# A change to a kernel

A Trainium2 kernel in raw Bass. Each change is traced through the code before it is run; then its result is given, and at the end why.

## The inputs

From the reference program:

~~~python
kernel_name = 'mk_gnn_preln_d4_gnn_r8_bb3ce4'
~~~

The reference program's inputs, by name, type and shape:

~~~text
x: float32 [6250, 64]
src: int32 [206250]
dst: int32 [206250]
edge_type_8: int32 [206250]
edge_weight: float32 [206250]
L0_gnn_W: float32 [64, 64]
L0_gnn_att_src: float32 [4, 16]
L0_gnn_att_dst: float32 [4, 16]
L0_gnn_bias: float32 [64]
L0_gnn_gamma: float32 [64]
L0_gnn_beta: float32 [64]
L1_gnn_weight: float32 [64, 64]
L1_gnn_bias: float32 [64]
L2_gnn_W: float32 [64, 64]
L2_gnn_b: float32 [64]
L3_gnn_basis1: float32 [4, 64, 64]
L3_gnn_comp1: float32 [8, 4]
L3_gnn_root1: float32 [64, 64]
L3_gnn_bias1: float32 [64]
L3_gnn_basis2: float32 [4, 64, 64]
L3_gnn_comp2: float32 [8, 4]
L3_gnn_root2: float32 [64, 64]
L3_gnn_bias2: float32 [64]
~~~

## The kernel

This version passes the check below. Parts that the changes do not touch are left out, as marked.

~~~python
import concourse.bass as bass
from concourse import mybir
from contextlib import ExitStack
NODES = 6250
EDGES = 206250
DIM = 64
HEADS = 4
CH = DIM // HEADS
RELS = 8
BASES = 4
SLOPE = 0.2
EPS = 1e-5
P = 128
WINDOWS = -(-NODES // P)
TAIL = NODES - (WINDOWS - 1) * P
ROWS = WINDOWS * P
COLS = -(-EDGES // P)
LASTW = WINDOWS - 1
PADNODE = ROWS - 1
assert PADNODE >= NODES
CHUNK = 7
CHUNKS = WINDOWS // CHUNK
assert CHUNK * CHUNKS == WINDOWS
HALVES = (slice(0, 4 * CHUNK), slice(4 * CHUNK, WINDOWS))
PARTS = 3
WIDE = DIM + 2 * HEADS
TW = 3 * WIDE
BIG = 1e30
RANGE = 80.0
NJ = 37
KEYS = 4 * WINDOWS
CPW = WINDOWS + 1
COLV = WINDOWS + 3
GS = (10, 8, 8, 8, 8, 8)
G0 = (0, 10, 18, 26, 34, 42)
# ... lines 36 to 42 stand in the diff
REC = 5
EW = REC * COLV
PADKEY = -1.0e6
STOP = 4
def ring_before(j, ring):
    if j >= ring:
        return True, j - ring
    return False, max(i for i in range(NJ) if i % ring == j % ring)
def is_zero(dx):
    return isinstance(dx, int) and dx == 0
def gnn_stack(nc, x, src, dst, etype, eweight, w0, att_src, att_dst, bias0, gamma0, beta0, w1t, b1, w2t, b2,
              basis1, comp1, root1, bias1, basis2, comp2, root2, bias2, out):
    f32, i32, bf16 = mybir.dt.float32, mybir.dt.int32, mybir.dt.bfloat16
    ALU, ACT, AX = mybir.AluOpType, mybir.ActivationFunctionType, mybir.AxisListType
    t0 = nc.dram_tensor("rows_l0", (ROWS, WIDE), f32, kind="Internal").ap()
    td = nc.dram_tensor("rows_dst", (ROWS, 8), f32, kind="Internal").ap()
    th = [None] + [nc.dram_tensor(f"rows_h{n}", (ROWS, DIM), f32, kind="Internal").ap() for n in range(1, 5)]
    codes = nc.dram_tensor("codes", (WINDOWS, 2, CPW, P), bf16, kind="Internal").ap()
    ctx = ExitStack()
    with ctx:
        def sb(name, shape, dt=f32):
            return ctx.enter_context(nc.sbuf_tensor(name, shape, dt))
# ... lines 65 to 127 left out
        class Carve:
            def __init__(self, at=0):
                self.at = at
            def take(self, n, dt=f32):
                size = n * (2 if dt is bf16 else 4)
                size = -(-size // 32) * 32
                a = self.at
                self.at += size
                assert self.at <= ARENA, self.at
                v = arena[:, a // 4:(a + size) // 4]
                if dt is not f32:
                    v = v.bitcast(dt)
                return v[:, 0:n]
# ... lines 141 to 146 left out
        Wrest = at_first[:, 896 + WCOLS:896 + WCOLS + (WCOLS - WSTART[3])]
        Wterm = Wrest[:, RELS * DIM:2 * RELS * DIM].rearrange("p (r o) -> p r o", r=RELS)
        W0 = Wall[:, 0:WIDE]
        Wr = Wall[:, WSTART[3]:].rearrange("p (n r o) -> p n r o", n=2, r=RELS + 1)
        HTN = 2 * CHUNK * 2 * P
        hT_first = ewB[:, 0:HTN // 2].bitcast(bf16).rearrange("p (a w b n) -> p a w b n", a=2, w=CHUNK, b=2)
        hT_later = arena[:, 0:HTN // 2].bitcast(bf16).rearrange("p (a w b n) -> p a w b n", a=2, w=CHUNK, b=2)
        cv = Carve()
        ECOLS = COLS + NJ
        gkey, w2 = cv.take(ECOLS), cv.take(ECOLS)
        tg32 = cv.take(ECOLS, bf16)
        rec_at = cv.at
        rec = cv.take(ECOLS * REC, bf16)
        rec3 = rec.rearrange("p (j f) -> p j f", f=REC)
        raw_at = cv.at
        E = cv.take(NJ * (EW + 4), bf16).rearrange("p (j c) -> p j c", j=NJ)
        cv.at = max(cv.at, raw_at + 3 * 6464)
        small_at = cv.at
        OK = Hp[:, :, :].rearrange("p w c -> p (w c)")[:, 0:NJ * KEYS].rearrange("p (j k) -> p j k", k=KEYS)
        CU = at_first[:, 0:(NJ - 1) * KEYS // 2].bitcast(bf16).rearrange("p (j k) -> p j k", k=KEYS)
        OS = tmp[:, :, :].rearrange("p w c -> p (w c)")[:, 0:NJ * P // 2].bitcast(bf16).rearrange(
            "p (j n) -> p j n", n=P)
# ... lines 169 to 174 stand in the diff
        kbase = cv.take(1)
        pbase = cv.take(4)
        pstep = cv.take(4)
        cdS = cv.take(3 * CPW, bf16).rearrange("p (t c) -> p t c", t=3)
        cb = cv.take(CPW, bf16)
        tcode = cv.take(2 * P, bf16)
        rc = Carve(raw_at)
        srcI, dstI, typI = (rc.take(COLS, i32) for _ in range(3))
        rc = Carve(rec_at)
        dstB_i, dstB = rc.take(COLS, i32), rc.take(COLS)
        rc = Carve(small_at)
        ewraw = rc.take(COLS)
        rc = Carve()
        OC = rc.take(WINDOWS * MC * P, bf16)[0:32].rearrange("p (w c) -> p w c", w=WINDOWS)
        fl = rc.take(4 * WINDOWS, bf16)[0:32].rearrange("p (t w) -> p t w", t=4)
        fs, fe, fz = (rc.take(4 * WINDOWS)[0:32].rearrange("p (t w) -> p t w", t=4) for _ in range(3))
        f1, f2, f3, f4 = (rc.take(WINDOWS)[0:32] for _ in range(4))
        cnt_junk = rc.take(WINDOWS * CPW, bf16)
        cv = Carve()
        BC = [cv.take(2 * GS[0] * P, bf16) for _ in range(3)]
        OT = [cv.take(2 * GS[0] * P, bf16) for _ in range(3)]
        OD = [cv.take(GS[0] * P, bf16).rearrange("p (k n) -> p k n", n=P) for _ in range(3)]
# ... lines 197 to 209 left out
        cv = Carve()
# ... lines 211 to 220 left out
        cv = Carve()
# ... lines 222 to 235 left out
        cv = Carve(2 * HTN)
# ... lines 237 to 246 left out
        late_at = cv.at
# ... lines 248 to 266 left out
        s_held, s_table, s_begin, s_out = sem("s_held"), sem("s_table"), sem("s_begin"), sem("s_out")
# ... lines 268 to 270 left out
        k_exp, k_perm, k_code, k_ew, k_cd = (sem(n) for n in ("k_exp", "k_perm", "k_code", "k_ew", "k_cd"))
# ... lines 272 to 297 left out
        def _(sp):
# ... lines 299 to 302 left out
            sp.dma_start(dstB_i, dst[0:1, :].to_broadcast((P, COLS))).then_inc(s_dstrow, 16)
# ... lines 304 to 307 left out
            for n, v in enumerate((bias0, gamma0, beta0, b1, b2, bias1, bias2)):
                sp.dma_start(rows[:, n, :], v.rearrange("(a c) -> a c", a=1).to_broadcast((P, DIM))).then_inc(s_wts3, 16)
            for n, (b, c, rt) in enumerate(((basis1, comp1, root1), (basis2, comp2, root2))):
# ... lines 311 to 313 left out
                sp.dma_start(comp[:, n, :, :].rearrange("p r b -> p (r b)"),
                             c.rearrange("r b -> (r b)").rearrange("(a c) -> a c", a=1)
                             .to_broadcast((P, RELS * BASES))).then_inc(s_wts3, 16)
            with sp.Fori(0, WINDOWS) as d:
# ... lines 318 to 325 left out
            with sp.If(runs > 1):
                for to, of in ((qrel.bitcast(i32), src), (qI[0], dst), (qI[1], etype), (qew, eweight)):
                    sp.dma_start(to, of).then_inc(q_load, 16)
            sp.wait_ge(s_t0, 2)
            sp.dma_start(td.rearrange("(w p) c -> p w c", p=P), dtab[:, :, :]).then_inc(s_table, 16)
            def load_codes(order, both, at):
                sp.wait_ge(s_begin, at + 1)
                with sp.Fori(0, WINDOWS) as d:
                    for g in range(NG):
# ... lines 335 to 338 left out
                        of = codes[bass.ds(d, 1), 0:2 if both else 1, G0[g]:G0[g] + GS[g], :]
                        m = (2 if both else 1) * GS[g] * P
                        sp.dma_start(to[:, 0:m].rearrange("p (t c) -> p t c", t=2 if both else 1),
                                     of.rearrange("o t k n -> o t (k n)")
                                     .to_broadcast((P, 2 if both else 1, GS[g] * P))).then_inc(f_bc[g % 3], 16)
# ... lines 344 to 358 left out
        def _(pool):
            pool.iota(iota_i[:, :], [[1, 3 * P]], base=0, channel_multiplier=0).then_inc(s_const, 1)
            pool.iota(pidx_i[:, :], [[1, 1]], base=0, channel_multiplier=1).then_inc(s_const, 1)
            pool.memset(ident[:, :], 0.0).then_inc(s_pool, 1)
            pool.memset(ones[:, :], 1.0).then_inc(s_const, 1)
            pool.memset(onesb[:, :], 1.0).then_inc(s_const, 1)
            pool.memset(epsc[:, :], EPS).then_inc(s_const, 1)
            pool.memset(m256[:, :], -256.0).then_inc(s_const, 1)
            pool.memset(identb[:, :], 0.0).then_inc(s_pool, 1)
            pool.wait_ge(s_pool, 2)
            for m in (ident, identb):
                pool.affine_select(out=m[:, :], in_=m[:, :], compare_op=ALU.not_equal, fill=1.0,
                                   base=0, pattern=[[-1, P]], channel_multiplier=1).then_inc(s_const, 1)
            pool.wait_ge(s_wts3, 16 * 17)
            made = 0
            for n in range(2):
                for b in range(BASES):
                    of_base = basis[:, n, b, :][:, None, :].to_broadcast((P, RELS, DIM))
                    of_relation = comp[:, n, :, b][:, :, None].to_broadcast((P, RELS, DIM))
                    total = Wr[:, n, 0:RELS, :]
                    term = total if b == 0 else Wterm
                    pool.tensor_tensor(term, of_base, of_relation, ALU.mult).then_inc(s_wr, 1)
                    made += 1
                    pool.wait_ge(s_wr, made)
                    if b > 0:
# ... lines 384 to 390 stand in the diff
                ins.then_inc(k_pool, 1)
# ... lines 392 to 399 stand in the diff
                plink(pool.tensor_scalar(isd, w2c, pbase[:, 1:2], None, ALU.is_equal))
                pool.wait_ge(k_rank, dx * NJ + NJ + 4)
                pool.sem_inc(s_held, 1)
                plink(pool.tensor_copy(rk, rank))
                pool.sem_inc(k_free, 1)
                plink(pool.tensor_scalar(gd, rk, 32.0, None, ALU.is_ge))
                plink(pool.tensor_tensor(gd, gd, isd, ALU.mult), True)
                plink(pool.tensor_scalar(t37, gd, -32.0, None, ALU.mult))
# ... lines 408 to 422 stand in the diff
                plink(pool.tensor_scalar(u37, oe, 32.0, 200.0, ALU.is_ge, ALU.mult))
# ... lines 424 to 435 stand in the diff
                at[0], at[1] = base, 0
                pool.wait_ge(k_code, dx + 1)
                pool.sem_inc(s_held, 1)
                plink(pool.tensor_scalar(cb, cdS[:, 1, :], float(P), -float(P), ALU.is_gt, ALU.mult))
                plink(pool.tensor_tensor(cdS[:, 2, :], cdS[:, 1, :], cb, ALU.add))
                plink(pool.tensor_copy(cdA3[:, bass.ds(dx, 1), :].rearrange("p w c -> p (w c)"), cdS[:, 2, :]))
# ... lines 442 to 451 stand in the diff
            def gather_all(n, table, width, by, tables, both=False):
                pool.wait_ge(s_table, 16 * tables)
                with pool.Fori(0, WINDOWS) as w:
                    with pool.Fori(0, COLS // STOP) as i:
                        for s in range(STOP):
                            pool.wait_ge(q_idx, (w + n * WINDOWS) * COLS + i * STOP + s + 1)
                            pool.sem_inc(s_held, 1)
                            pool.indirect_dma_start(
                                qG[:, 0:width], None, table,
                                bass.IndirectOffsetOnAxis(ap=qidx[:, s, by:by + 1], axis=0)).then_inc(q_gath[n][s], 16)
                            if both:
                                pool.indirect_dma_start(
                                    qD[:, 0:8], None, td,
                                    bass.IndirectOffsetOnAxis(ap=qidx[:, s, 1:2], axis=0)).then_inc(q_gath[n][s], 16)
            with pool.If(runs > 1):
                gather_all(0, t0, WIDE, 0, 1)
            steps = [0]
            def mlink(ins):
                steps[0] += 1
                ins.then_inc(f_mstep, 1)
                pool.wait_ge(f_mstep, steps[0])
# ... lines 473 to 477 left out
            def split_few(of, rest, to, v, hi, mid, lo):
                mlink(pool.tensor_copy(to[:, :, hi:hi + v], of))
                mlink(pool.tensor_tensor(rest, of, to[:, :, hi:hi + v], ALU.subtract))
# ... lines 481 to 489 left out
            def few_bc(a, n):
                return a[:, :, None].to_broadcast((P, MC, n))
# ... lines 492 to 495 left out
            with pool.Else():
# ... lines 497 to 499 left out
                for g in range(NG):
# ... lines 501 to 505 left out
                    if g == 4:
                        pool.wait_ge(f_mexp, 1)
                        for h in range(HEADS):
                            mlink(pool.tensor_tensor(
                                Wm[:, :, h * CH:(h + 1) * CH], Gm[:, :, h * CH:(h + 1) * CH],
                                Wm[:, :, DIM + h:DIM + h + 1].to_broadcast((P, MC, CH)), ALU.mult))
                        split_few(Wm, Gm[:, :, 0:WV], W3m, WV, 0, WV, 2 * WV)
                with pool.Fori(1, WINDOWS) as d:
# ... lines 514 to 528 left out
            with pool.Else():
# ... lines 530 to 537 left out
                with pool.Fori(1, WINDOWS) as d:
                    for g in range(NG):
                        lowest(1, d, g, DIM)
            for n in (3, 4):
# ... lines 542 to 545 left out
                with pool.Else():
# ... lines 547 to 549 left out
                    with pool.Fori(0, WINDOWS) as d:
# ... lines 551 to 554 left out
        def _(act):
            for n, v in enumerate((att_src, att_dst)):
                act.dma_start(att[:, n, :], v.rearrange("h c -> (h c)").rearrange("(a c) -> a c", a=1)
                              .to_broadcast((P, DIM))).then_inc(s_wts, 16)
# ... lines 559 to 590 left out
            copy_turned(0)
            act.sem_inc(k_rank, 4)
            act.sem_inc(k_tdma, 16)
            act.sem_inc(k_tcode, 1)
            def rank_column(dx, j):
                act.wait_ge(k_pref, dx * NJ + j + 1)
                act.activation(junk[:, j % 4, :], ps[j % 4][:, 0:KEYS], ACT.Relu, bias=m256[:, 0:1],
                               accum_out=rank[:, j:j + 1]).then_inc(k_rank, 1)
            def evict_codes(dx):
                act.wait_ge(k_perm, dx * NJ + 2 * NJ)
                act.wait_ge(k_tr, dx + 1)
                by_field = ps[4][:, 0:EW].rearrange("p (f c) -> p f c", f=REC)
                act.activation(cdS[:, 0:2, :], by_field[:, 0:2, 0:CPW], ACT.Copy)
                act.activation(csA3[:, bass.ds(dx, 1), :].rearrange("p w c -> p (w c)"), by_field[:, 0, 0:CPW], ACT.Copy)
                act.activation(cdtA3[:, bass.ds(dx, 1), :].rearrange("p w c -> p (w c)"), by_field[:, 1, 0:CPW], ACT.Copy)
                act.activation(m0[:, bass.ds(dx, 1), 0:REC].rearrange("p w f -> p (w f)"),
                               by_field[0:32, :, CPW], ACT.Copy)
                act.activation(m0[:, bass.ds(dx, 1), REC:REC + 2].rearrange("p w f -> p (w f)"),
                               ps[4][0:32, EW:EW + 2], ACT.Copy).then_inc(k_code, 1)
            def evict_turned(dx):
                act.wait_ge(k_tr, dx + 2)
                act.wait_ge(k_tdma, dx * 16 + 16)
# ... lines 613 to 634 stand in the diff
                n = dx * NG + g
                act.wait_ge(f_whole, 2 * order * NN + n + 3)
                act.wait_ge(f_scat, 2 * order * NN + n + 2)
                act.activation(W3[g % 2][:, 0:GS[g], 0:v], Wf[g % 2][:, 0:GS[g], 0:v], ACT.Copy).then_inc(f_high, 1)
            def middle(order, dx, g, v):
                n = dx * NG + g
                act.wait_ge(f_rest, order * NN + n + 1)
                act.activation(W3[g % 2][:, 0:GS[g], v:2 * v], Rf[g % 2][:, 0:GS[g], 0:v], ACT.Copy).then_inc(f_mid, 1)
            def exponents(dx, g):
                act.wait_ge(f_mx, dx * NG + g + 1)
                act.activation(Wf[g % 2][:, 0:GS[g], DIM:WV], mx[g % 2][:, 0:GS[g], :], ACT.Exp).then_inc(f_exp, 1)
            act.wait_ge(s_self, 1)
            act.activation(ns[:, 1, :, :], ns[:, 0, :, :], ACT.Exp).then_inc(s_pself, 1)
            act.wait_ge(s_begin, 1)
            with act.If(runs > 1):
                with act.Fori(0, WINDOWS) as w:
                    with act.Fori(0, COLS) as i:
                        act.wait_ge(q_ei, w * COLS + i + 1)
                        act.activation(qx[:, 0:HEADS], qx[:, 8:8 + HEADS], ACT.Exp).then_inc(q_eo, 1)
            with act.Else():
                exponents(0, 0)
                def attend(dx, first, last):
                    for g in range(NG):
# ... lines 658 to 661 left out
                        elif not last:
                            exponents(dx + 1, 0)
                        if first and g == 3:
# ... lines 665 to 667 left out
                with act.Fori(1, LASTW) as d:
# ... lines 669 to 674 left out
            with act.If(runs < 2):
                with act.Fori(0, WINDOWS) as d:
# ... lines 677 to 689 left out
            with act.If(runs < 2):
                with act.Fori(0, WINDOWS) as d:
# ... lines 692 to 698 left out
            for n in (3, 4):
                o = n - 3
                act.wait_ge(s_begin, n + 1)
                with act.If(runs < 2):
# ... lines 703 to 722 left out
                    def relate(dx, first, last):
                        for g in range(NG):
                            if g < NG - 1:
                                gathered(dx, g + 1)
                            elif not last:
                                gathered(dx + 1, 0)
                            if not first:
# ... lines 730 to 740 left out
                    with act.Fori(1, LASTW) as d:
# ... lines 742 to 750 left out
        def _(pe):
# ... lines 752 to 786 left out
            pe.sem_inc(k_perm, NJ)
            pe.sem_inc(k_tr, 1)
            pe.wait_ge(s_keys, 1)
            def prefix(dx, j, first):
                if j % 8 == 0:
                    pe.wait_ge(k_oh, dx * NB + j // 8 + 1)
                if j > 1:
                    pe.wait_ge(k_cum, dx * NA + j - 1)
                here, i = ring_before(j, 4)
                if here or not first:
                    pe.wait_ge(k_rank, dx * NJ + (i + 5 if here else i + 5 - NJ))
                to = ps[j % 4][:, 0:KEYS]
                if j > 0:
                    pe.matmul(to, onesb[:, :], (OK if j == 1 else CU)[:, j - 1, :], start=True, stop=False)
                pe.matmul(to, own_b[:, :], OK[:, j, :], start=(j == 0), stop=True).then_inc(k_pref, 1)
            def permute(dx, j):
                if j % 8 == 0:
                    pe.wait_ge(k_exp, dx * NB + j // 8 + 1 + NB)
                if j == 0 and not is_zero(dx):
                    pe.wait_ge(k_ew, dx)
                pe.matmul(ps[4][:, 0:EW + 2], OS[:, j, :], E[:, j, 0:EW + 2],
                          start=(j == 0), stop=(j == NJ - 1)).then_inc(k_perm, 1)
            def overflow(dx):
                pe.wait_ge(k_ov, dx + 1)
                pe.matmul(ps[6][:, 0:NJ], before_b[:, :], ovb, start=True, stop=True)
                pe.matmul(ps[6][:, NJ:2 * NJ], onesb[:, :], ovb, start=True, stop=True).then_inc(k_ovp, 1)
            def turn_codes(dx):
                pe.wait_ge(k_cd, dx + 1)
                pe.wait_ge(k_tcode, dx + 1)
# ... lines 816 to 838 stand in the diff
                      start=True, stop=True)
            pe.matmul(ps[1][0:32, 0:4 * WINDOWS], onesb[0:32, 0:32], fl.rearrange("p t w -> p (t w)"),
                      start=True, stop=True).then_inc(k_flp, 1)
            pe.wait_ge(k_oc, 1)
            for m in range(MC):
                for w in range(WINDOWS):
                    last = pe.matmul(ps[2][:, m * 8:(m + 1) * 8], OC[:, w, m * P:(m + 1) * P], m0[:, w, :],
                                     start=(w == 0), stop=(w == LASTW))
            last.then_inc(k_mi, 1)
            pe.wait_ge(s_statD, 1)
            pe.wait_ge(k_tcode, WINDOWS + 1)
            pe.matmul(ps[5][:, 0:9], ones[0:9, :], stD[:, :], start=True, stop=True).then_inc(s_statA, 1)
            pe.wait_ge(s_statD, 2)
            pe.matmul(ps[4][:, 0:1], ones[:, :], c0f[:, 0:1], start=True, stop=True).then_inc(s_statA, 1)
            pe.wait_ge(s_runs, 1)
            runs = pe.value_load(runs_i[0:1, 0:1], min_val=1, max_val=2)
            def add_all(n, v):
                with pe.Fori(0, WINDOWS) as w:
                    with pe.Fori(0, COLS) as i:
                        pe.wait_ge(q_in, (w + n * WINDOWS) * COLS + i + 1)
                        for a in range(PARTS):
                            last = pe.matmul(ps[0][:, 0:v], qS, q3[:, a, 0:v], start=(a == 0), stop=(a == PARTS - 1))
# ... lines 861 to 877 left out
            with pe.If(runs > 1):
                with pe.Fori(0, WINDOWS) as w:
                    with pe.Fori(0, COLS) as i:
# ... lines 881 to 925 left out
            def edge_pass(order, v, used, attends):
                def body(dx, last):
                    for g in range(NG):
                        if g < NG - 2:
                            gather(order, dx, g + 2, attends)
                        elif not last:
# ... lines 932 to 935 left out
                with pe.Fori(0, LASTW) as d:
# ... lines 937 to 975 left out
            with pe.Else():
                build(0, 0)
                def count(dx, last):
                    for g in range(NG):
                        if g < NG - 1:
                            build(dx, g + 1)
                        elif not last:
                            build(dx + 1, 0)
                        apply(dx, g)
                with pe.Fori(0, LASTW) as d:
# ... lines 986 to 994 left out
            for n in (3, 4):
# ... lines 996 to 999 left out
                with pe.Else():
# ... lines 1001 to 1061 left out
                    def relate(dx, first, last):
                        for g in range(NG):
                            if g < NG - 1:
                                gather_rows(dx, g + 1)
                            elif not last:
                                gather_rows(dx + 1, 0)
                            if not first:
# ... lines 1069 to 1078 left out
                    with pe.Fori(1, LASTW) as d:
# ... lines 1080 to 1085 left out
        def _(dve):
            done = [0]
            def link(ins):
                done[0] += 1
                ins.then_inc(s_dve, 1)
                dve.wait_ge(s_dve, done[0])
            def bc(a, n):
                return a[:, :, None].to_broadcast((*a.shape, n)) if len(a.shape) == 2 else \
                    a[:, :, :, None].to_broadcast((*a.shape, n))
            def along(n, m=WINDOWS):
                return rows[:, n, :][:, None, :].to_broadcast((P, m, DIM))
# ... lines 1097 to 1227 left out
            dve.memset(rec3[:, COLS:, :], 0.0)
            dve.tensor_scalar(rec3[:, 0:COLS, 1], dr, 1.0, None, ALU.add)
            dve.tensor_scalar(rec3[:, 0:COLS, 0], sr, 1.0, None, ALU.add)
            link(dve.tensor_copy(rec3[:, 0:COLS, 2], ewraw))
            link(dve.tensor_tensor(ewraw, ewraw, rec3[:, 0:COLS, 2], ALU.subtract))
            link(dve.tensor_copy(rec3[:, 0:COLS, 3], ewraw))
            link(dve.tensor_tensor(rec3[:, 0:COLS, 4], ewraw, rec3[:, 0:COLS, 3], ALU.subtract))
# ... lines 1235 to 1241 left out
            dve.sem_inc(k_exp, NB)
            dve.sem_inc(s_keys, 1)
            at = [None, 0]
            def klink(ins):
                at[1] += 1
                ins.then_inc(k_step, 1)
                dve.wait_ge(k_step, at[0] + at[1])
            def fours(of):
                return bc(of, 4)
            def compare(to, iota_of, codes4):
                sz, n = to.shape[1], to.shape[2]
                return dve.tensor_tensor(to.rearrange("p k (n t) -> p k n t", t=4),
                                         iota_of[:, 0:n].rearrange("p (n t) -> p n t", t=4)[:, None, :, :]
                                         .to_broadcast((P, sz, n // 4, 4)),
                                         codes4[:, :, None, :].to_broadcast((P, sz, n // 4, 4)), ALU.is_equal)
            def keys_of(dx):
                c = dve.value_load(c0i[0:1, bass.ds(dx, 1)], min_val=0, max_val=COLS - 1)
                if not is_zero(dx):
                    dve.wait_ge(k_oh, dx * NB)
                klink(dve.tensor_scalar(keym4, fours(gkey[:, bass.ds(c, NJ)]), kbase[:, 0:1], None, ALU.add))
                klink(dve.tensor_scalar(kbase, kbase, -256.0, None, ALU.add))
            def key_hots(dx, b):
                a, z = BATCHES[b]
                if not is_zero(dx):
                    dve.wait_ge(k_pref, dx * NJ + (min(z + 1, NJ) - NJ))
                compare(OK[:, a:z, :], iotab, keym4[:, a:z, :]).then_inc(k_oh, 1)
            def overflow(dx):
                dve.wait_ge(k_ovp, dx + 1)
                klink(dve.tensor_tensor_scan(oscan, ps[6][:, NJ:2 * NJ], zero37, 0.0, ALU.add, ALU.add))
                klink(dve.tensor_tensor(oe, oscan, ps[6][:, 0:NJ], ALU.add))
                klink(dve.tensor_tensor(oe, oe, ps[6][:, NJ:2 * NJ], ALU.subtract))
                dve.sem_inc(k_oe, 1)
            def columns_hot(dx):
                dve.wait_ge(k_slot, dx + 1)
                dve.wait_ge(k_exp, dx * NB + NB)
                klink(compare(OCOL, iotab, colv4))
            def cumulate(dx, j):
                if j == 1 or j % 8 == 0:
                    dve.wait_ge(k_oh, dx * NB + j // 8 + 1)
                if j > 1:
                    dve.wait_ge(k_cum, dx * NA + j - 1)
                dve.tensor_tensor(CU[:, j, :], OK[:, j, :], (OK if j == 1 else CU)[:, j - 1, :],
                                  ALU.add).then_inc(k_cum, 1)
            def fields(a, z):
                to = (P, z - a, REC, COLV // 4, 4)
                dve.tensor_tensor(E[:, a:z, 0:EW].rearrange("p j (f n t) -> p j f n t", f=REC, t=4),
                                  OCOL[:, a:z, :].rearrange("p j (n t) -> p j n t", t=4)[:, :, None, :, :].to_broadcast(to),
# ... lines 1289 to 1346 stand in the diff
            for t in range(4):
                dve.tensor_scalar(fs[:, t, :], m0[:, :, 6], 32.0 * t, None, ALU.is_equal)
            link(dve.tensor_scalar(f1, m0[:, :, 1], 0.0, None, ALU.is_gt))
            link(dve.tensor_tensor(fl, fs, f1[:, None, :].to_broadcast((32, 4, WINDOWS)), ALU.mult))
            dve.sem_inc(k_fl, 1)
            link(dve.memset(fz, 0.0))
            dve.wait_ge(k_flp, 1)
            pref4, tot4 = (ps[b][0:32, 0:4 * WINDOWS].rearrange("p (t w) -> p t w", t=4) for b in (0, 1))
            for t in range(4):
                last = dve.tensor_tensor_scan(fs[:, t, :], tot4[:, t, :], fz[:, t, :], 0.0, ALU.add, ALU.add)
            link(last)
            link(dve.tensor_tensor(fe, fs, pref4, ALU.add))
            link(dve.tensor_tensor(fe, fe, tot4, ALU.subtract))
            link(dve.tensor_tensor(fe, fe, fl, ALU.mult))
            link(dve.tensor_reduce(f2, fe.rearrange("p t w -> p w t"), AX.X, ALU.add))
            link(dve.tensor_scalar(f3, f2, 32.0, 96.0, ALU.is_ge, ALU.mult))
            link(dve.tensor_scalar(f4, f2, 64.0, 96.0, ALU.is_ge, ALU.mult))
            link(dve.tensor_tensor(f3, f3, f4, ALU.add))
            link(dve.tensor_scalar(f4, f2, 96.0, 1000.0, ALU.is_ge, ALU.mult))
            link(dve.tensor_tensor(f3, f3, f4, ALU.add))
            link(dve.tensor_scalar(f1, f1, -1000.0, 1000.0, ALU.mult, ALU.add))
# ... lines 1368 to 1390 left out
            for to, of in ((mrel, m_dst), (msrel, m_src)):
                link(dve.tensor_tensor(m_t, of, m_far, ALU.add))
                link(dve.tensor_tensor(to[:, :, :], m_t[:, None, :].to_broadcast((P, WINDOWS, MC)),
                                       bc(winrow[:, :], MC), ALU.subtract))
            link(dve.tensor_tensor(mtyp8[:, :, :], iota[:, 0:8][:, None, :].to_broadcast((P, MC, 8)), bc(m_typ, 8),
# ... lines 1396 to 1411 left out
            link(dve.tensor_copy(amax[:, :, :], stA[:, 0:4][:, None, :].to_broadcast((P, WINDOWS, HEADS))))
# ... lines 1413 to 1422 left out
            def highest_scores():
# ... lines 1424 to 1429 left out
                four = ident[:, None, :].to_broadcast((P, HEADS, P))
# ... lines 1431 to 1433 left out
                with dve.Fori(0, WINDOWS) as w:
                    with dve.Fori(0, COLS // STOP) as i:
# ... lines 1436 to 1453 left out
            def every_edge(n, kind, v):
                dve.tensor_copy(qrel, qsrc if kind == "count" else qdst)
                settle()
                with dve.Fori(0, WINDOWS) as w:
                    if kind == "relation":
                        dve.memset(qZ, 0.0)
                    with dve.Fori(0, COLS // STOP) as i:
                        for s in range(STOP):
# ... lines 1462 to 1476 left out
                            elif kind == "count":
                                dve.tensor_copy(qW[:, 0:DIM], qG[:, 0:DIM])
                                dve.memset(qW[:, DIM:DIM + 1], 1.0)
                            elif kind == "weight":
                                dve.tensor_scalar(qW[:, 0:DIM], qG[:, 0:DIM], qew[:, col], None, ALU.mult)
                                dve.tensor_scalar(qW[:, DIM:WIDE], iota[:, 0:RELS], qtyp[:, col], None, ALU.is_equal)
                            else:
                                dve.tensor_scalar(q8, iota[:, 0:RELS], qtyp[:, col], None, ALU.is_equal)
                                settle()
                                dve.tensor_tensor(qW.rearrange("p (r c) -> p r c", r=RELS),
                                                  qG[:, 0:DIM][:, None, :].to_broadcast((P, RELS, DIM)),
# ... lines 1488 to 1564 left out
            def flink(ins):
                at[1] += 1
                ins.then_inc(f_step, 1)
                dve.wait_ge(f_step, at[0] + at[1])
            def turned_one_hots(dx, g, order, both, one_hot, of):
# ... lines 1570 to 1574 left out
                elif g >= 3:
                    dve.wait_ge(r_gath, dx * (CPW // 2) + ((order - 2) * WINDOWS * (CPW // 2) + G0[g - 2] // 2))
                elif order > 2 or not is_zero(dx):
                    dve.wait_ge(r_gath, dx * (CPW // 2) + ((order - 2) * WINDOWS * (CPW // 2)
                                                           + (G0[g + 3] + GS[g + 3] - CPW) // 2))
                dve.tensor_scalar(one_hot[g % 3][:, 0:m], of[g % 3][:, 0:m], pidx[:, 1:2], None,
                                  ALU.is_equal).then_inc(made, 1)
            def edge_pass(order, ofs, v, h_links, attends):
# ... lines 1583 to 1619 left out
                def rest(dx, g):
# ... lines 1621 to 1623 left out
                    if counts:
                        t = typS[:, bass.ds(dx * CPW + G0[g], sz)]
                        dve.tensor_tensor(W3[g % 2][:, 0:sz, 3 * DIM:3 * DIM + RELS],
                                          iotab[:, 0:RELS][:, None, :].to_broadcast((P, sz, RELS)), bc(t, RELS),
# ... lines 1628 to 1651 left out
                def body(dx, first, last):
                    for g in range(NG):
# ... lines 1654 to 1656 left out
                        elif not last:
# ... lines 1658 to 1663 left out
                        elif not last:
# ... lines 1665 to 1667 left out
                        if g == 2 and not first:
                            evict(dx - 1, 1)
                        if g == 3:
                            few(dx)
                            if attends and first:
# ... lines 1673 to 1677 left out
                at[0], at[1] = ofs, 0
# ... lines 1679 to 1683 left out
                at[0], at[1] = ofs + 1, 0
                body(0, True, False)
                with dve.Fori(1, LASTW) as d:
                    at[0], at[1] = d * S + (ofs + 1 - h_links), 0
                    body(d, False, False)
                at[0], at[1] = LASTW * S + (ofs + 1 - h_links), 0
# ... lines 1690 to 1716 left out
            def count_pass(ofs):
# ... lines 1718 to 1749 left out
                def body(dx, first):
                    codes_of(dx)
                    for g in range(NG):
                        one_hots(dx, g)
                        if g == 2 and not first:
# ... lines 1755 to 1759 left out
                at[0], at[1] = ofs, 0
                body(0, True)
                with dve.Fori(1, WINDOWS) as d:
                    at[0], at[1] = d * 10 + (ofs - 3), 0
                    body(d, False)
                at[0], at[1] = ofs + 10 * WINDOWS - 3, 0
# ... lines 1766 to 1800 left out
            def relation_pass(o, ofs):
# ... lines 1802 to 1835 left out
                def body(dx, first, last):
                    for g in range(NG):
                        if g == 0 and not first:
# ... lines 1839 to 1841 left out
                        elif not last:
# ... lines 1843 to 1845 left out
                        elif not last:
                            one_hots(dx + 1, 0)
                        if g == 1 and not first:
# ... lines 1849 to 1851 left out
                        if g == 5 and not first:
                            take_out(dx - 1)
                at[0], at[1] = ofs, 0
# ... lines 1855 to 1857 left out
                at[0], at[1] = ofs + 1, 0
                body(0, True, False)
                with dve.Fori(1, LASTW) as d:
                    at[0], at[1] = d * 2 + ofs, 0
                    body(d, False, False)
                at[0], at[1] = LASTW * 2 + ofs, 0
# ... lines 1864 to 1922 left out
~~~

## The check

Each version is built for the chip and then run in the instruction-level simulator with its race detector on. The run must end, and the outputs must be finite and agree with the reference within bounds. A version can fail by a data race, a semaphore race, a deadlock, NaN or inf, wrong values, a read of memory that it has not written, or a refusal by the build. The simulator fills memory that was never written with NaN and refuses most reads of bytes that still belong to an earlier tile.

## Change 1, to the kernel above

~~~diff
--- before.py
+++ after.py
@@ -36,7 +36,7 @@
 NG = len(GS)
 assert sum(GS) == CPW
 MC = 3
-LAG = 24
+LAG = 10
 BATCHES = ((0, 8), (8, 16), (16, 24), (24, 32), (32, NJ))
 NB = len(BATCHES)
 NA = NJ - 2
@@ -169,6 +169,7 @@
         OCOL = cv.take(NJ * COLV, bf16).rearrange("p (j c) -> p j c", c=COLV)
         junk = cv.take(4 * KEYS, bf16).rearrange("p (r k) -> p r k", r=4)
         keym4, colv4, slot4 = (cv.take(NJ * 4, bf16).rearrange("p (j t) -> p j t", t=4) for _ in range(3))
+        XO = cv.take(NJ * 2, bf16).rearrange("p (j t) -> p j t", t=2)
         rank, rk, w2c, isd, gd, t37, r2, colv, slot, oe, oscan, zero37, u37 = (cv.take(NJ) for _ in range(13))
         tgc, ovb = cv.take(NJ, bf16), cv.take(NJ, bf16)
         rec4 = cv.take(NJ * REC * 4, bf16).rearrange("p (j f t) -> p j f t", f=REC, t=4)
@@ -384,7 +385,7 @@
                         pool.tensor_tensor(total, total, term, ALU.add).then_inc(s_wr, 1)
                         made += 1
                         pool.wait_ge(s_wr, made)
-            PA, PC = 24, 3
+            PA, PC = 26, 3
             at = [None, 0]
             def plink(ins, hold=False):
                 at[1] += 1
@@ -392,8 +393,8 @@
                 pool.wait_ge(k_pool, at[0] + at[1])
                 if hold:
                     pool.sem_inc(s_held, 1)
-            def places(dx, first):
-                at[0], at[1] = (0 if first else dx * (PA + PC) - PC), 0
+            def places(dx, base):
+                at[0], at[1] = base, 0
                 c = pool.value_load(c0i[0:1, bass.ds(dx, 1)], min_val=0, max_val=COLS - 1)
                 plink(pool.tensor_tensor(w2c, w2[:, bass.ds(c, NJ)], pbase[:, 0:1].to_broadcast((P, NJ)), ALU.add))
                 plink(pool.tensor_copy(tgc, tg32[:, bass.ds(c, NJ)]), True)
@@ -408,15 +409,9 @@
                 plink(pool.tensor_tensor(r2, rk, t37, ALU.add), True)
                 plink(pool.tensor_scalar(ovb, r2, 32.0, None, ALU.is_ge))
                 pool.sem_inc(k_ov, 1)
-                pool.wait_ge(k_exp, dx * NB + NB)
-                pool.sem_inc(s_held, 1)
-                plink(pool.tensor_copy(rec4, rec3[:, bass.ds(c, NJ), :][:, :, :, None].to_broadcast((P, NJ, REC, 4))), True)
                 plink(pool.tensor_scalar(colv, gd, pbase[:, 2:3], None, ALU.mult))
                 plink(pool.tensor_tensor(colv, colv, w2c, ALU.add))
                 plink(pool.tensor_tensor(slot, r2, tgc, ALU.add))
-                pool.wait_ge(k_perm, dx * NJ + NJ)
-                plink(pool.tensor_tensor(E[:, :, EW:EW + 1].rearrange("p j c -> p (j c)"), ovb, w2c, ALU.mult))
-                plink(pool.tensor_tensor(E[:, :, EW + 1:EW + 2].rearrange("p j c -> p (j c)"), ovb, tgc, ALU.mult))
                 plink(pool.tensor_tensor(pbase[:, :], pbase[:, :], pstep[:, :], ALU.add))
                 pool.wait_ge(k_oe, dx + 1)
                 pool.sem_inc(s_held, 1)
@@ -424,12 +419,17 @@
                 plink(pool.tensor_tensor(u37, u37, oe, ALU.add))
                 plink(pool.tensor_tensor(u37, u37, slot, ALU.subtract))
                 plink(pool.tensor_tensor(u37, u37, ovb, ALU.mult))
-                plink(pool.tensor_tensor(slot4, slot[:, :, None].to_broadcast((P, NJ, 4)),
-                                         u37[:, :, None].to_broadcast((P, NJ, 4)), ALU.add), True)
+                plink(pool.tensor_tensor(slot, slot, u37, ALU.add), True)
                 plink(pool.tensor_scalar(u37, colv, -1.0, float(CPW), ALU.mult, ALU.add))
                 plink(pool.tensor_tensor(u37, u37, ovb, ALU.mult))
-                plink(pool.tensor_tensor(colv4, colv[:, :, None].to_broadcast((P, NJ, 4)),
-                                         u37[:, :, None].to_broadcast((P, NJ, 4)), ALU.add))
+                plink(pool.tensor_tensor(colv, colv, u37, ALU.add))
+                pool.wait_ge(k_exp, dx * NB + NB)
+                pool.sem_inc(s_held, 1)
+                plink(pool.tensor_copy(rec4, rec3[:, bass.ds(c, NJ), :][:, :, :, None].to_broadcast((P, NJ, REC, 4))), True)
+                plink(pool.tensor_copy(slot4, slot[:, :, None].to_broadcast((P, NJ, 4))), True)
+                plink(pool.tensor_copy(colv4, colv[:, :, None].to_broadcast((P, NJ, 4))))
+                plink(pool.tensor_tensor(XO[:, :, 0], ovb, w2c, ALU.mult))
+                plink(pool.tensor_tensor(XO[:, :, 1], ovb, tgc, ALU.mult))
                 pool.sem_inc(k_slot, 1)
                 assert at[1] == PA
             def untyped_codes(dx, base):
@@ -442,10 +442,12 @@
                 pool.sem_inc(k_cd, 1)
                 assert at[1] == PC
             pool.wait_ge(s_keys, 1)
-            places(0, True)
-            with pool.Fori(1, WINDOWS) as d:
-                places(d, False)
-                untyped_codes(d - 1, d * (PA + PC) - PC + PA)
+            places(0, 0)
+            places(1, PA)
+            with pool.Fori(2, WINDOWS) as d:
+                places(d, d * (PA + PC) - 2 * PC)
+                untyped_codes(d - 2, d * (PA + PC) - 2 * PC + PA)
+            untyped_codes(LASTW - 1, WINDOWS * (PA + PC) - 2 * PC)
             untyped_codes(LASTW, WINDOWS * (PA + PC) - PC)
             pool.wait_ge(s_runs, 1)
             runs = pool.value_load(runs_i[0:1, 0:1], min_val=1, max_val=2)
@@ -613,22 +615,23 @@
                 act.activation(tcode[0:CPW, :], psb[5][0:CPW, 0:2 * P], ACT.Copy).then_inc(k_tcode, 1)
             for j in range(NJ):
                 rank_column(0, j)
-            def sort_body(dx, first, last):
+            def sort_body(dx, ranks, done):
                 for j in range(NJ):
-                    if not last:
+                    if ranks:
                         if j == 0:
                             act.wait_ge(k_free, dx + 1)
                         rank_column(dx + 1, j)
-                    if j == 1 and not first:
-                        evict_codes(dx - 1)
-                    if j == 34 and not first:
-                        evict_turned(dx - 1)
+                    if j == 1 and done:
+                        evict_codes(dx - 2)
+                    if j == 34 and done:
+                        evict_turned(dx - 2)
             sort_body(0, True, False)
-            with act.Fori(1, LASTW) as d:
-                sort_body(d, False, False)
+            sort_body(1, True, False)
+            with act.Fori(2, LASTW) as d:
+                sort_body(d, True, True)
             sort_body(LASTW, False, True)
-            evict_codes(LASTW)
-            evict_turned(LASTW)
+            sort_body(WINDOWS, False, True)
+            sort_body(WINDOWS + 1, False, True)
             act.wait_ge(s_runs, 1)
             runs = act.value_load(runs_i[0:1, 0:1], min_val=1, max_val=2)
             def highest(order, dx, g, v):
@@ -816,23 +819,22 @@
                 pe.sem_inc(s_held, 1)
                 pe.transpose(psb[5][0:CPW, 0:P], cdS[:, 0, :], identb[:, :])
                 pe.transpose(psb[5][0:CPW, P:2 * P], cdS[:, 2, :], identb[:, :]).then_inc(k_tr, 1)
-            def sort_body(dx, first, last):
-                for t in range(NJ):
-                    if not last:
+            def sort_body(dx, ranks, placed, expanded, done):
+                for t in range(NJ + LAG):
+                    if t < NJ and ranks:
                         prefix(dx + 1, t, False)
-                    if t == 10:
+                    if t == 12 and placed:
                         overflow(dx)
-                    if t >= LAG:
-                        for j in range(3 * (t - LAG), min(3 * (t - LAG) + 3, NJ)):
-                            permute(dx, j)
-                    if t == 33 and not first:
-                        turn_codes(dx - 1)
-            for j in range(NJ):
-                prefix(0, j, True)
-            sort_body(0, True, False)
-            with pe.Fori(1, LASTW) as d:
-                sort_body(d, False, False)
-            sort_body(LASTW, False, True)
+                    if t >= LAG and expanded:
+                        permute(dx - 1, t - LAG)
+                    if t == 33 and done:
+                        turn_codes(dx - 2)
+            sort_body(0, True, True, False, False)
+            sort_body(1, True, True, True, False)
+            with pe.Fori(2, LASTW) as d:
+                sort_body(d, True, True, True, True)
+            sort_body(LASTW, False, True, True, True)
+            sort_body(WINDOWS, False, False, True, True)
             turn_codes(LASTW)
             pe.wait_ge(k_fl, 1)
             pe.matmul(ps[0][0:32, 0:4 * WINDOWS], before_b[0:32, 0:32], fl.rearrange("p t w -> p (t w)"),
@@ -1289,58 +1291,69 @@
                                   rec4[:, a:z, :, :][:, :, :, None, :].to_broadcast(to), ALU.mult)
             def sums_of(b):
                 return range(max(BATCHES[b][0], 1), min(BATCHES[b][1], NJ - 1))
-            def expand(dx, b, keys):
+            def expand(dx, b, to_come, of):
                 a, z = BATCHES[b]
                 if b == 0:
                     dve.wait_ge(k_perm, dx * NJ + NJ)
-                sums = []
-                if keys and b > 0:
-                    key_hots(dx + 2, b - 1)
-                    sums = list(sums_of(b - 1))
+                    dve.tensor_copy(E[:, :, EW:EW + 2], XO)
+                n, sums = 0, range(0)
+                if of is not None:
+                    key_hots(to_come, of)
+                    sums = sums_of(of)
                 for c in range(a, z, 2):
                     e = min(c + 2, z)
                     fields(c, e)
-                    if sums:
-                        cumulate(dx + 2, sums.pop(0))
+                    if n < len(sums):
+                        cumulate(to_come, sums[n])
+                        n += 1
                     last = compare(OS[:, c:e, :], iotab, slot4[:, c:e, :])
                     if e == z:
                         last.then_inc(k_exp, 1)
-                    if sums:
-                        cumulate(dx + 2, sums.pop(0))
-                for j in sums:
-                    cumulate(dx + 2, j)
+                    if n < len(sums):
+                        cumulate(to_come, sums[n])
+                        n += 1
+                for j in sums[n:]:
+                    cumulate(to_come, j)
             def evict_weights(dx):
                 dve.wait_ge(k_code, dx + 1)
                 by_field = ps[4][:, 2 * COLV:EW].rearrange("p (f c) -> p c f", f=3)[:, 0:CPW, :]
                 dve.tensor_reduce(ewB[:, bass.ds(dx * CPW, CPW)], by_field, AX.X, ALU.add).then_inc(k_ew, 1)
-            def sort_body(dx, first, keys):
-                overflow(dx)
-                if not first:
-                    evict_weights(dx - 1)
+            def all_keys(dx, b):
+                key_hots(dx, b)
+                for j in sums_of(b):
+                    cumulate(dx, j)
+            def sort_body(dx, placed, expanded, keys, done):
                 if keys:
                     keys_of(dx + 2)
-                columns_hot(dx)
+                if expanded:
+                    columns_hot(dx - 1)
                 for b in range(NB):
-                    expand(dx, b, keys)
+                    if expanded:
+                        expand(dx - 1, b, dx + 2 if keys else None, b - 1 if keys and b > 0 else None)
+                    elif keys and b > 0:
+                        all_keys(dx + 2, b - 1)
+                    if b == 0 and done:
+                        evict_weights(dx - 2)
+                    if b == 1 and placed:
+                        overflow(dx)
                 if keys:
-                    key_hots(dx + 2, NB - 1)
-                    for j in sums_of(NB - 1):
-                        cumulate(dx + 2, j)
+                    all_keys(dx + 2, NB - 1)
             at[0], at[1] = 0, 0
             for d in range(2):
                 keys_of(d)
                 for b in range(NB):
-                    key_hots(d, b)
-                    for j in sums_of(b):
-                        cumulate(d, j)
+                    all_keys(d, b)
             at[0], at[1] = 4, 0
-            sort_body(0, True, True)
-            with dve.Fori(1, LASTW - 1) as d:
-                at[0], at[1] = d * 6 + 4, 0
-                sort_body(d, False, True)
-            at[0], at[1] = (LASTW - 1) * 6 + 4, 0
-            sort_body(LASTW - 1, False, False)
-            sort_body(LASTW, False, False)
+            sort_body(0, True, False, True, False)
+            sort_body(1, True, True, True, False)
+            at[0], at[1] = None, 0
+            with dve.Fori(2, LASTW - 1) as d:
+                at[0], at[1] = d * 6 + 3, 0
+                sort_body(d, True, True, True, True)
+            at[0], at[1] = (LASTW - 1) * 6 + 3, 0
+            sort_body(LASTW - 1, True, True, False, True)
+            sort_body(LASTW, True, True, False, True)
+            sort_body(WINDOWS, False, True, False, True)
             evict_weights(LASTW)
             dve.wait_ge(k_code, WINDOWS)
             link(dve.tensor_copy(m0[:, :, 7], iota[0:32, 0:WINDOWS]))
~~~

### Trace

1. Hunks in order.
   - `LAG` goes from 24 to 10.
   - `XO` is carved: 37*2 bf16 = 148 B, rounded to 160 B per partition.
   - `PA` becomes 26, and `places` takes `base`.
   - The `rec4`, `slot4` and `colv4` writes move behind one `k_exp` wait. The two products for E's extra columns now go to `XO`.
   - The Pool driver runs `places(0)` and `places(1)` ahead, with `untyped_codes` two windows behind.
   - The Activation `sort_body` gets flags and evicts window dx-2.
   - The PE `sort_body` gets flags, permutes dx-1 and turns dx-2. The loop `for j in range(NJ): prefix(0, j, True)` is among the minus lines. Semaphores, among others: `k_pref`, `k_rank`, `k_perm`, `k_tr`, `k_ovp`.
   - The Vector side: `expand` copies `XO` into E and runs for dx-1, with `all_keys`, new flags and new `k_step` bases.

2. Carve and operands of `XO`. The 160 B of growth is small, and ARENA's size is left out, so no sum can be formed. `XO[:, :, 0]` is [P, 37] with stride 2, and Pool writes it from SBUF operands `ovb`, `w2c` and `tgc`, which is legal. Vector reads it in `dve.tensor_copy(E[:, :, EW:EW + 2], XO)`, where both sides are [P, 37, 2]. E has EW+4 columns, so the slice fits. The writer comes before `pool.sem_inc(k_slot, 1)`, each `plink` waits for its own completion, and `columns_hot(dx - 1)` waits `k_slot` before `expand`. That closes the first read.

3. Is the `assert at[1] == PA` met? The Pool links in `places` are:
   - w2c, tgc, isd, rk, gd, gd, t37, r2, ovb: 9.
   - colv, colv, slot, pbase: 13.
   - four u37 and slot: 18.
   - u37, u37, colv: 21.
   - rec4, slot4, colv4, XO, XO: 26.

   This equals PA, so the build passes the assert.

4. Pool bases. Places(0) starts at 0 and places(1) at 26, ending at 52. For d=2 the base is 2*29-6 = 52, correct. The loop covers 2..48, 47 trips of 29, ending at 52+1363 = 1415. The next base is 49*29-6 = 1415, and the last is 49*29-3 = 1418. All agree.

5. Vector bases. The first keys use 4 links. `sort_body(0)` has keys 2 + overflow 3 = 5, and `sort_body(1)` has 2+1+3 = 6, ending at 15. For d=2 the base is 2*6+3 = 15. For d=47 the base is 285: the loop over 2..46 has 45 trips, and 15+270 = 285. Correct.

6. Does `XO` survive until it is read? Pool's `places(dx)` overwrites it after `k_exp >= dx*5+5`. The initial `sem_inc(k_exp, NB)` gives 5, so for dx=1 the wait is 10, meaning `expand(0)` has signalled its last batch. The last increment is on the final compare, and the E copy is earlier on the same in-order Vector queue. No early overwrite appears.

7. PE's start. After `pe.wait_ge(s_keys, 1)` and the definitions, the first call is now `sort_body(0, True, True, False, False)`. At t=0 it issues `prefix(dx + 1, t, False)`, that is `prefix(1, 0, False)`. Who issues `prefix(0, ...)`? Calls exist only inside `sort_body`, with dx+1. The smallest dx is 0, so the smallest window is 1. The printed PE text runs from `s_keys` through the sort bodies with no gap hiding another call. Window 0 therefore has no prefix matmuls.

8. What waits on them? Activation still has `for j in range(NJ): rank_column(0, j)`, whose first wait is `k_pref >= 0*37+0+1 = 1`. The increment of `k_pref` is in `prefix`. PE's `prefix(1, 0, False)` takes these waits before its matmul:
   - j % 8 == 0: `k_oh >= 1*5+0+1 = 6`.
   - `ring_before(0, 4)` gives False and the largest i below 37 with i%4==0, which is 36. With `first` False the wait is `k_rank >= 37 + (36+5-37) = 41`.

   `k_rank` starts at 4 by `act.sem_inc(k_rank, 4)`, and only the 37 rank columns of window 0 can bring it to 41.

9. Could Vector at least give `k_oh` 6? Its prologue for d=0 does five `key_hots(0, b)` without a `k_pref` wait, so `k_oh` becomes 5. The `cumulate(0, j)` calls follow and wait only `k_oh` and `k_cum`. For d=1, `keys_of(1)` waits `k_oh >= 5` and passes. Then `key_hots(1, 0)` waits `k_pref >= 37 + (9-37) = 9`. No prefix has been issued, so Vector stops there with `k_oh` = 5.

10. The standing state is this.
    - PE waits for `k_oh` 6, held by Vector.
    - Vector waits for `k_pref` 9, held by PE.
    - Activation waits for `k_pref` 1, held by PE.
    - Pool in `places(0, 0)` reaches `pool.wait_ge(k_rank, dx * NJ + NJ + 4)` = 41 and waits on Activation.

    A seed of `k_pref` in unseen code seems excluded by the counts: `rank_column(0, 0)` needing 1 and `key_hots(1, 0)` needing 9 both mean exactly j+1 finished prefixes of window 0. Even if one wait were lifted, the total would be 48*37 = 1776 increments against a last wait of 49*37 = 1813.

11. Does anything reach a different fault earlier? Before the stop, Vector writes `OK` and `CU` of window 0 as before. Pool's first two links touch `w2c` and `tgc`, then `isd`, whose inputs are carved and written under the old names. None of these has a new reader before the stop. Later changes are not reached: overflow at t=12, permute at t>=10, `evict_codes(dx - 2)` at j=1.

12. Weighing. The counts of steps 3 to 5 and the buffer order of step 6 hold. The removed loop of step 7 leaves a cycle among PE, Vector and Activation on every schedule, at the first window. The only competitor is a build refusal over arena size, with 160 B of growth and nothing printed that points to it. The forecast is that the run hangs with no engine able to advance.

Verdict before the run: it deadlocks (chance of passing: 2 in 100).

### Result

The version deadlocked.

~~~text
DeadlockException: Deadlock detected!
simulate(): machine quiescent with 27 timeline(s) still parked — deadlock:
  core 0 I-10777: parked on SemWait { wait: SyncWait { sync_type: semaphore, id: 144, ant_name: Some("k_pref"), wait_mode: sem_ge_imm, wait_value: Some(9), wait_reg: None }, receive_overhead_ns: 7 }
  core 0 I-1491: parked on SemWait { wait: SyncWait { sync_type: semaphore, id: 144, ant_name: Some("k_pref"), wait_mode: sem_ge_imm, wait_value: Some(1), wait_reg: None }, receive_overhead_ns: 8 }
[cut]
~~~

## Trying a fix

Step 7 found the fault: no `prefix(0, ...)` is left on PE. In the message, `k_pref` 9 is the wait of `key_hots(1, 0)` and `k_pref` 1 that of `rank_column(0, 0)`; the rest is cut. A repair must supply window 0's 37 prefixes before PE's first `sort_body`.

~~~diff
--- before.py
+++ after.py
@@ -830,4 +830,6 @@
                     if t == 33 and done:
                         turn_codes(dx - 2)
+            for j in range(NJ):
+                prefix(0, j, True)
             sort_body(0, True, True, False, False)
             sort_body(1, True, True, True, False)
~~~

Window 0 now raises `k_pref` to 37, so Activation can bring `k_rank` to 41 and Vector can finish window 1's keys. Total prefixes become 49*37 = 1813, matching the last wait. The lagged order also closes: `turn_codes` at t=33 follows the 33 prefixes that the last expansion batch needs. The risk is a race or a hang in the two-window lag, for instance with the left-out DMA code around `k_tdma`; it looks small. Chance of passing: 90 in 100.

The patched version passed the check.

The patched version passed, so the restored prefixes complete the two-window pipeline and no second fault showed; it was not run on a chip. This cures the fault: window 0 gets the matmuls it lacked. It gives up no part of the change, since these prologue lines run before the lagged bodies. The forecast's doubt about `k_tdma` rested on left-out lines, and the run brought no fault there.

## Why change 1 failed

The rule comes from the code: a wait needs an increment that can be issued before it passes. Before the change, the PE loop over `prefix(0, j, True)` supplied window 0, ahead of bodies that issue only window dx+1. A chip would be harmed too, since the hang page of the Trainium skill lists unsatisfiable semaphore waits as a cause (not run).

The trace in hindsight. The deciding step is 7, which asks who issues `prefix(0, ...)` and finds nobody. Steps 8 and 9 give the waits that the message shows unmet.

Step 12 is false in "a cycle among PE, Vector and Activation": at the stop PE stands at `k_oh` 6 and Vector at `k_pref` 9, a cycle of two. Activation and Pool hang off it, because PE's `k_rank` wait of 41 comes later.

The recounts hold: 26 links, bases 52, 1415, 1418, 15 and 285, and 48*37 = 1776 against 1813.

Step 10 inferred that unseen code does not seed `k_pref`; the unmet wait of 1 settles that. The arena-size doubt of steps 2 and 12 rested on left-out lines. The build reached the simulator, which settles it. The patched version passed with the new carve, links and bases as the change wrote them.

To carry over. When a software pipeline is rewritten so that its body issues work for window dx+1, check which lines still issue window 0, and compare the total increments with the last wait on each semaphore.
